# A change to a kernel

A Trainium2 kernel in Tile for eight cores. Each change is traced through the code before it is run; then its result is given, and at the end why.

## The inputs

From the reference program:

~~~python
kernel_name = 'mk_adaln_d1_jaxref_r8_e7a46e'
~~~

The reference program's inputs, by name, type and shape, before any split over the cores:

~~~text
L0_attn_x: bfloat16 [4, 512, 256]
L0_attn_wq: bfloat16 [2048, 256]
L0_attn_wk: bfloat16 [2048, 256]
L0_attn_wv: bfloat16 [2048, 256]
L0_attn_wo: bfloat16 [256, 2048]
L0_attn_q_norm_w: bfloat16 [128]
L0_attn_k_norm_w: bfloat16 [128]
L0_attn_rope_cos: bfloat16 [256, 64]
L0_attn_rope_sin: bfloat16 [256, 64]
L0_ffn_gate_weight: bfloat16 [64, 256]
L0_ffn_Wg: bfloat16 [64, 176, 256]
L0_ffn_Wu: bfloat16 [64, 176, 256]
L0_ffn_Wd: bfloat16 [64, 256, 176]
L0_ffn_Sg: bfloat16 [352, 256]
L0_ffn_Su: bfloat16 [352, 256]
L0_ffn_Sd: bfloat16 [256, 352]
L0_c: bfloat16 [4, 256]
L0_wmod: bfloat16 [256, 1536]
~~~

## The kernel

This version passes the check below. Parts that the changes do not touch are left out, as marked.

~~~python
from contextlib import ExitStack
import numpy as np
import concourse.bass as bass
from concourse import mybir
from concourse.replica_groups import get_cc_xor_peer_info
BF = mybir.dt.bfloat16
F = mybir.dt.float32
H = mybir.dt.float16
R = mybir.dt.float32r
U32 = mybir.dt.uint32
I32 = mybir.dt.int32
ALU = mybir.AluOpType
AF = mybir.ActivationFunctionType
AX = mybir.AxisListType
PSUM = bass.MemoryType.PSUM
DRAM = bass.MemoryType.DRAM
GROUPS = [list(range(8))]
C3 = ("core_a", "core_b", "hbm")
C2 = ("core_a", "core_b")
def input_shard_spec():
    return {
        "L0_attn_x": (C2, None, None),
        "L0_attn_wq": ("hbm", None),
        "L0_attn_wk": ("hbm", None),
        "L0_attn_wv": ("hbm", None),
        "L0_attn_wo": (None, "hbm"),
        "L0_ffn_Wg": (C3, None, None),
        "L0_ffn_Wu": (C3, None, None),
        "L0_ffn_Wd": (C3, None, None),
        "L0_c": (C2, None),
    }
def _tables():
    q = np.arange(768)
    c, e = q % 96, q // 96
    je = np.arange(128)
    ee, jj = je % 8, je // 8
    t = {}
    match = ee[:, None] == e[None, :]
    t["crow"] = np.where(match, c[None, :], -1)
    t["match8"] = (ee[:, None] == np.arange(8)[None, :]) * 1.0
    t["c95"] = np.where(t["match8"] > 0, 95.0, -1.0)
    t["lexcl"] = ((ee[:, None] == ee[None, :]) & (jj[:, None] < jj[None, :])) * 1.0
    selo = np.zeros((128, 6, 128))
    for x in q[c == 95]:
        m, p = divmod(x, 128)
        selo[p, m, ee == e[x]] = 1
    t["selo"] = selo
    t["mask16"] = (jj[:, None] == np.arange(16)[None, :]) * 1.0
    f = {}
    f["is95"] = (c.reshape(6, 128).T == 95) * 4096.0
    f["mb"] = (je[:, None] >= 80) * 1.0
    f["ms"] = (je[:, None] >= 32) * 1.0
    eq = e.reshape(6, 128).T
    et = np.zeros((128, 6, 120))
    for m in range(6):
        et[np.arange(128), m, 56 + eq[:, m]] = 1
    rows = np.concatenate([np.arange(2048), c])[None]
# ... lines 58 to 63 left out
def kernel(tc, ins, outs):
    nc = tc.nc
    V, A, G, T, S = nc.vector, nc.scalar, nc.gpsimd, nc.tensor, nc.sync
    I = {k.replace("L0_attn_", "").replace("L0_ffn_", "").replace("L0_", ""): v[:] for k, v in ins.items()}
# ... lines 68 to 78 left out
    with ExitStack() as top:
        P = top.enter_context(tc.sbuf_pool(name="P", bufs=1))
        DR = top.enter_context(tc.tile_pool(name="DR", bufs=1, space=DRAM))
        def sb(shape, dt, name):
            return P.tile(shape, dt, name=name)
        PX = top.enter_context(tc.sbuf_pool(name="PX", bufs=2))
        att = ExitStack()
        W = att.enter_context(tc.sbuf_pool(name="W", bufs=1))
        x_sb = W.tile([128, 4, 256], BF, name="x_sb")
        x_r = x_d.rearrange("(j p) d -> p j d", p=128)
        S.dma_start(out=x_sb[:], in_=x_r)
# ... lines 90 to 93 left out
        def load_T(w):
            wT[w] = W.tile([128, 2, 1024], BF, name=w + "T")
            S.dma_start_transpose(wT[w][:], I[w])
# ... lines 97 to 99 left out
        S.dma_start(out=wmod[:, :, 0:512], in_=wm_d[:, :, 0:512])
        load_T("wq")
        cs = sb([8, 2, 64], BF, "cs")
        S.dma_start(out=cs[:, 0, :], in_=I["rope_cos"][bass.ds(half * 8, 8), :])
        S.dma_start(out=cs[:, 1, :], in_=I["rope_sin"][bass.ds(half * 8, 8), :])
        qk = sb([8, 2, 128], BF, "qk")
        S.dma_start(out=qk[:, 0, :], in_=I["q_norm_w"].unsqueeze(0).broadcast_to([8, 128]))
        S.dma_start(out=qk[:, 1, :], in_=I["k_norm_w"].unsqueeze(0).broadcast_to([8, 128]))
        load_T("wv")
        woT = W.tile([128, 8, 256], BF, name="woT")
        S.dma_start_transpose(woT[:], I["wo"])
        S.dma_start(out=wmod[:, :, 512:1536], in_=wm_d[:, :, 512:1536])
        x_own = sb([128, 2, 256], BF, "x_own")
        S.dma_start(out=x_own[:], in_=x_d[bass.ds(half * 256, 256), :].rearrange("(j p) d -> p j d", p=128))
        gaten = sb([64, 256], BF, "gaten")
        S.dma_start(out=gaten[:], in_=I["gate_weight"])
# ... lines 116 to 129 left out
        S.dma_start(out=hc[:], in_=hcat[:])
        hv, o = {}, 0
# ... lines 132 to 135 left out
        S.dma_start(out=fc[:], in_=fcat[:])
        fv, o = {}, 0
# ... lines 138 to 141 left out
        S.dma_start(out=rowc[:], in_=rows_d[:].broadcast_to([128, 2816]))
        iot, cthr = rowc[:, 0:2048], rowc[:, 2048:2816]
        esel = sb([128, 6, 64], H, "esel")
        S.dma_start(out=esel[:], in_=etc_d[:, :, bass.ds(56 - pid * 8, 64)])
        idf = sb([128, 128], F, "idf")
# ... lines 147 to 150 left out
        idh = sb([128, 128], H, "idh")
# ... lines 152 to 158 left out
        jnk = sb([128, 1], F, "jnk")
        onesm = sb([128, 128], H, "onesm")
        G.memset(onesm[:], 1.0)
        c128 = sb([128, 2], H, "c128")
        G.memset(c128[:], 128.0)
        mean_ = sb([128, 128], F, "mean_")
        G.memset(mean_[:], 1.0 / 256)
        selk = sb([32, 16], R, "selk")
        V.tensor_tensor(selk[:], idf[0:32, 0:16], idf[0:32, 16:32], op=ALU.add)
        ones2 = sb([128, 2], H, "ones2")
        V.tensor_copy(ones2[:], onesm[:, 0:2])
        cT = sb([128, 2], F, "cT")
        scf = sb([128, 2], F, "scf")
        sc = sb([128, 2], H, "sc")
        modc = sb([128, 12], F, "modc")
# ... lines 174 to 176 left out
        ga = sb([128, 256], F, "ga")
        sbr, cbr = sb([128, 256], H, "sbr"), sb([128, 256], H, "cbr")
        gTc = sb([128, 2, 64], F, "gTc")
        crow64 = sb([128, 64], F, "crow64")
        gcol = sb([128, 8], F, "gcol")
        part = sb([128, 4, 256], H, "part")
        def gsign(E, out, in_, tmp):
            E.tensor_scalar(tmp, in_, 0.0, 2.0, op0=ALU.is_ge, op1=ALU.mult)
            E.tensor_scalar(tmp, tmp, 1.0, None, op0=ALU.subtract)
            E.tensor_tensor(out, in_, tmp, op=ALU.mult)
            E.tensor_scalar(out, out, 0.25, None, op0=ALU.max)
            E.tensor_tensor(out, out, tmp, op=ALU.mult)
        with att as st:
            W2 = st.enter_context(tc.sbuf_pool(name="W2", bufs=2))
            pA = st.enter_context(tc.tile_pool(name="pA", bufs=1, space=PSUM))
            pB = st.enter_context(tc.tile_pool(name="pB", bufs=2, space=PSUM))
            pC = st.enter_context(tc.tile_pool(name="pC", bufs=3, space=PSUM))
            pD = st.enter_context(tc.tile_pool(name="pD", bufs=2, space=PSUM))
            ET = mybir.EngineType
            st.enter_context(tc.manual_schedule(engines={ET.PE, ET.Activation, ET.DVE, ET.Pool}))
            st1 = W.tile([128, 4, 6], F, name="st1")
            mv1 = W.tile([128, 4, 2], F, name="mv1")
            rs1 = W.tile([128, 4], F, name="rs1")
            xn = W.tile([128, 4, 256], F, name="xn")
            wR = {w: W.tile([128, 2, 1024], R, name=w + "R") for w in ("wk", "wq")}
            hT = W.tile([128, 2, 512], R, name="hT")
            hT16 = W.tile([128, 2, 512], H, name="hT16")
            wjunk = W.tile([128, 512], BF, name="wjunk")
# ... lines 205 to 219 left out
            pj = pB.tile([128, 512], F, name="pj", tag="b")
            for _ in range(11):
                T.matmul(pj[:], lhsT=wjunk[:, 0:128], rhs=wjunk[:], start=True, stop=True)
            pts = [pC.tile([128, 512], F, name="pt", tag="c") for _ in range(2)]
            for j in range(4):
# ... lines 225 to 227 left out
                if j == 1:
                    pm = pD.tile([128, 4], F, name="pm", tag="a")
# ... lines 230 to 237 left out
            vt = W.tile([128, 4, 8, 130], H, name="vt")
            V.memset(vt[:, :, :, 128:130], 1.0)
            oT = W.tile([128, 8, 512], H, name="oT")
            epsb = W.tile([128, 1], F, name="epsb")
            V.memset(epsb[:], 1e-6)
            def proj(p, w, h):
                for k in range(2):
                    T.matmul(p, lhsT=wR[w][:, k, h * 128 : h * 128 + 128], rhs=hT[:, k, :], start=k == 0, stop=k == 1)
            def kproj(h):
                pk[h] = pC.tile([128, 512], F, name="pk", tag="c")
                proj(pk[h][:], "wk", h)
                sqk[h] = W2.tile([128, 512], H, name="sqk", tag="sqk", bufs=3)
                A.activation(sqk[h][:], pk[h][:], AF.Square)
            def knorm(h):
                ssb[h] = pD.tile([128, 512], F, name="ssb", tag="a")
                T.matmul(ssb[h][:], lhsT=onesm[:], rhs=sqk[h][:], start=True, stop=True)
                rb = W2.tile([128, 512], F, name="rb", tag="rb", bufs=3)
                A.activation(rb[:], ssb[h][:], AF.Abs_reciprocal_sqrt, bias=epsb[:], scale=1.0 / 128)
                kT[h] = W2.tile([128, 512], R, name="kT", tag="kT", bufs=8)
                V.scalar_tensor_tensor(kT[h][:], pk[h][:], gcol[:, h : h + 1], rb[:], op0=ALU.mult, op1=ALU.mult)
            def qproj(h, ev):
                pq = pB.tile([128, 512], F, name="pq", tag="b")
                proj(pq[:], "wq", h)
                qT[h] = W2.tile([128, 512], R, name="qT", tag="qT", bufs=4)
                (A.copy if ev is A else V.tensor_copy)(qT[h][:], pq[:])
                sqq[h] = PX.tile([128, 512], H, name="sqq", tag="sqq")
                G.tensor_tensor(sqq[h][:], qT[h][:].bitcast(F), qT[h][:].bitcast(F), op=ALU.mult)
            def qnorm(h):
                pss = pA.tile([128, 4], F, name="pss", tag="s")
                for i in range(4):
                    T.matmul(pss[:, i : i + 1], lhsT=sqq[h][:, i * 128 : i * 128 + 128], rhs=onesm[:, 0:1], start=True, stop=True)
                rq[h] = W.tile([128, 4], F, name=f"rq{h}")
                V.tensor_scalar(rq[h][:], pss[:], 1.0 / 128, 1e-6, op0=ALU.mult, op1=ALU.add)
                G.tensor_tensor(rq[h][:], rq[h][:], mh[:, 0:4], op=ALU.pow)
            def gcols():
                csq = W.tile([8, 2, 64], F, name="csq")
                V.tensor_tensor(csq[:], cs[:], cs[:], op=ALU.mult)
                cs2 = W.tile([8, 64], F, name="cs2")
                V.tensor_tensor(cs2[:], csq[:, 0, :], csq[:, 1, :], op=ALU.add)
                qkw = W.tile([8, 128], F, name="qkw")
# ... lines 278 to 282 left out
                pg = pD.tile([128, 8], F, name="pg", tag="a")
                T.transpose(pg[:], qkw[:], idf[0:8, 0:8])
                V.tensor_copy(gcol[:], pg[:])
            def vproj(j, n, ev):
                pp = pB.tile([128, 512], F, name="pp", tag="b")
                for k in range(2):
                    T.matmul(pp[:], lhsT=hT16[:, k, j * 128 : j * 128 + 128], rhs=wT["wv"][:, k, n * 512 : n * 512 + 512], start=k == 0, stop=k == 1)
                (A.copy if ev is A else V.tensor_copy)(vt[:, j, n * 4 : n * 4 + 4, 0:128], pp[:].rearrange("p (h d) -> p h d", d=128))
            pws = []
            def wo_(hs, ts=range(4)):
                for i in ts:
                    for h in hs:
                        T.matmul(pws[i][:], lhsT=oT[:, h, i * 128 : i * 128 + 128], rhs=woT[:, h, :], start=h == 0, stop=h == 7)
            blk = lambda i: i * (i + 1) // 2 * 128
            att_ = {}
            def scores(h):
                tnh = W2.tile([128, 1280], F, name="tnh", tag="tnh", bufs=3)
                att_[h] = {"tnh": tnh}
                p3 = pC.tile([128, 512], F, name="psc", tag="c")
                p2 = pC.tile([128, 512], F, name="psc", tag="c")
                p1 = pC.tile([128, 512], F, name="psc", tag="c")
                att_[h]["psc"] = ((3, p3[:]), (2, p2[:, 0:384]), (1, p1[:, 0:256]), (0, p2[:, 384:512]))
                for i, dst in att_[h]["psc"]:
                    n = (i + 1) * 128
                    T.matmul(dst, lhsT=qT[h][:, i * 128 : i * 128 + 128], rhs=kT[h][:, 0:n], start=True, stop=True)
            def tanhs(h):
                tnh = att_[h]["tnh"]
                for i, dst in att_[h]["psc"]:
                    n = (i + 1) * 128
                    A.activation(tnh[:, blk(i) : blk(i) + n], dst, AF.Tanh, scale=rq[h][:, i : i + 1])
            def masks(h):
                tnh = att_[h]["tnh"]
                B = lambda i, j: tnh[:, blk(i) + j * 128 : blk(i) + j * 128 + 128]
                for i in (3, 2, 1, 0):
                    dg = B(i, i)
                    G.affine_select(dg, dg, pattern=[[-1, 128]], compare_op=ALU.is_ge, fill=-1e4, base=0, channel_multiplier=1)
            def maxes(h):
                mx = W2.tile([128, 4], F, name="mx", tag="mx")
                nmx = W2.tile([128, 4], F, name="nmx", tag="nmx")
                att_[h]["nmx"] = nmx
                for i in (3, 2, 1, 0):
                    V.tensor_reduce(mx[:, i : i + 1], att_[h]["tnh"][:, blk(i) : blk(i + 1)], axis=AX.X, op=ALU.max)
                V.tensor_scalar(nmx[:], mx[:], -50.0, None, op0=ALU.mult)
            def exps(h):
                pr_ = W2.tile([128, 1280], H, name="pr_", tag="pr_")
                att_[h]["pr"] = pr_
                for i in (3, 2, 1, 0):
                    n = (i + 1) * 128
                    A.activation(pr_[:, blk(i) : blk(i) + n], att_[h]["tnh"][:, blk(i) : blk(i) + n], AF.Exp, scale=50.0, bias=att_[h]["nmx"][:, i : i + 1])
            SP_ = ((1, (3, 10)), (0, (0, 3)))
            def ptrans(h):
                pT = W2.tile([128, 1280], H, name="pT", tag="pT")
                att_[h]["pT"] = pT
                for u, (a, b) in SP_:
                    ptp = pD.tile([128, 1024], H, name="ptp", tag="a")
                    for n in range(a, b):
                        T.transpose(ptp[:, (n - a) * 128 : (n - a) * 128 + 128], att_[h]["pr"][:, n * 128 : n * 128 + 128], idh[:])
                    (A.copy if h == 7 and u == 0 else V.tensor_copy)(pT[:, a * 128 : b * 128], ptp[:, 0 : (b - a) * 128])
            def av(h, mm=True, ev=True):
                if mm:
                    av_mm(h)
                if ev:
                    av_ev(h)
            def av_mm(h):
                att_[h]["po"] = {}
                pT = att_[h]["pT"]
                for u, _ in SP_:
                    po = pB.tile([128, 2, 130], F, name="po", tag="b")
                    att_[h]["po"][u] = po
                    for i in (2 * u, 2 * u + 1):
                        for j in range(i + 1):
                            T.matmul(po[:, i % 2, :], lhsT=pT[:, blk(i) + j * 128 : blk(i) + j * 128 + 128], rhs=vt[:, j, h, :], start=j == 0, stop=j == i)
            def av_ev(h):
                on = W2.tile([128, 4, 128], H, name="on", tag="on")
                rinv = W2.tile([128, 4], F, name="rinv", tag="rinv")
                att_[h]["on"] = on
                for u, _ in SP_:
                    po = att_[h]["po"][u]
                    V.reciprocal(rinv[:, 2 * u : 2 * u + 2], po[:, :, 128])
                    V.tensor_tensor(on[:, 2 * u : 2 * u + 2, :], po[:, :, 0:128], rinv[:, 2 * u : 2 * u + 2].unsqueeze(2).broadcast_to([128, 2, 128]), op=ALU.mult)
            def otrans(h, ev):
                pot = pD.tile([128, 512], H, name="pot", tag="a")
                for i in range(4):
                    T.transpose(pot[:, i * 128 : i * 128 + 128], att_[h]["on"][:, i, :], idh[:])
                (A.copy if ev is A else V.tensor_copy)(oT[:, h, :], pot[:])
            scb = W.tile([128, 2, 128], H, name="scb")
            gatef = W.tile([64, 256], F, name="gatef")
            gTr = W.tile([128, 2, 64], F, name="gTr")
            gTs = W.tile([128, 2, 64], F, name="gTs")
            def mods_cols():
                pm2 = pB.tile([128, 8], F, name="pm2", tag="b")
                for i in range(4, 12):
                    for k in range(2):
                        T.matmul(pm2[:, i - 4 : i - 3], lhsT=wmod[:, k, i * 128 : i * 128 + 128], rhs=sc[:, k : k + 1], start=k == 0, stop=k == 1)
                V.tensor_copy(modc[:, 4:12], pm2[:])
            def mods_row(i, dst):
                pmr = pB.tile([128, 256], F, name="pmr", tag="b")
                for k in range(2):
                    T.matmul(pmr[:], lhsT=scb[:, k, :], rhs=wmod[:, k, i * 256 : i * 256 + 256], start=k == 0, stop=k == 1)
                V.tensor_scalar(dst[:], pmr[:], 1.0 if i == 4 else 0.0, None, op0=ALU.add)
            def gates():
                pgt = pB.tile([128, 2, 64], F, name="pgt", tag="b")
                for k in range(2):
                    T.transpose(pgt[:, k, :], gatef[:, k * 128 : k * 128 + 128], idf[0:64, 0:64])
                V.tensor_copy(gTr[:], pgt[:])
            def signs():
                G.tensor_scalar(modc[:, 8:10], modc[:, 8:10], 1.0, None, op0=ALU.add)
                for k in range(2):
                    G.tensor_scalar(gTs[:, k, :], gTr[:, k, :], modc[:, 8 + k : 9 + k], None, op0=ALU.mult)
                gsign(G, gac[:], modc[:, 4:6], gtc[:])
                gsign(G, gbc[:], modc[:, 10:12], gtc[:])
            def gates2():
                pga = pB.tile([128, 256], F, name="pga", tag="b")
                for k in range(2):
                    T.matmul(pga[:, k * 128 : k * 128 + 128], lhsT=gac[:, k : k + 1].broadcast_to([128, 128]), rhs=idf[:], start=True, stop=True)
                V.tensor_copy(ga[:], pga[:])
                pmn = pB.tile([128, 2, 64], F, name="pmn", tag="b")
                for k in range(2):
                    T.matmul(pmn[:, 0, :], lhsT=mean_[:], rhs=gTs[:, k, :], start=k == 0, stop=k == 1)
                for k in range(2):
                    T.matmul(pmn[:, 1, :], lhsT=modc[:, 6 + k : 7 + k].broadcast_to([128, 128]), rhs=gTr[:, k, :], start=k == 0, stop=k == 1)
                V.tensor_tensor(gTc[:], gTs[:], pmn[:, 0:1, :].broadcast_to([128, 2, 64]), op=ALU.subtract)
                V.tensor_copy(crow64[:], pmn[:, 1, :])
            for k in range(2):
                G.tensor_copy(hT16[:, k, :], hT[:, k, :].bitcast(F))
            G.tensor_copy(scb[:], sc[:].unsqueeze(2).broadcast_to([128, 2, 128]))
            gcols()
            kproj(0)
# ... lines 411 to 435 left out
            def open_wo():
                pws.extend(p_.tile([128, 256], F, name="pw_", tag=t_) for p_, t_ in ((pC, "c"), (pC, "c"), (pC, "c"), (pA, "s")))
# ... lines 438 to 468 left out
            open_wo()
            wo_(range(5))
            exps(6)
            maxes(7)
            av_ev(5)
            otrans(5, V)
            ptrans(6)
            gates2()
            av(6)
            exps(7)
            wo_([5])
            otrans(6, V)
            ptrans(7)
            wo_([6])
            pos = []
            on = W2.tile([128, 4, 128], H, name="on", tag="on")
            rinv = W2.tile([128, 4], F, name="rinv", tag="rinv")
            pT = att_[7]["pT"]
            for u in (1, 0):
                po = pB.tile([128, 2, 130], F, name="po", tag="b")
                pos.append(po)
                for i in (2 * u, 2 * u + 1):
                    for j in range(i + 1):
                        T.matmul(po[:, i % 2, :], lhsT=pT[:, blk(i) + j * 128 : blk(i) + j * 128 + 128], rhs=vt[:, j, 7, :], start=j == 0, stop=j == i)
                V.reciprocal(rinv[:, 2 * u : 2 * u + 2], po[:, :, 128])
                V.tensor_scalar(on[:, 2 * u, :], po[:, 0, 0:128], rinv[:, 2 * u : 2 * u + 1], None, op0=ALU.mult)
                A.activation(on[:, 2 * u + 1, :], po[:, 1, 0:128], AF.Copy, scale=rinv[:, 2 * u + 1 : 2 * u + 2])
            A.activation(jnk[:], eps5[:], AF.Abs_reciprocal_sqrt)
            for u in (1, 0):
                pot = pD.tile([128, 256], H, name="pot", tag="a")
                for i in range(2):
                    T.transpose(pot[:, i * 128 : i * 128 + 128], on[:, 2 * u + i, :], idh[:])
                V.tensor_copy(oT[:, 7, u * 256 : u * 256 + 256], pot[:])
                for i in (2 * u, 2 * u + 1):
                    wo_([7], (i,))
                for i in (2 * u, 2 * u + 1):
                    V.tensor_tensor(part[:, i, :], pws[i][:], ga[:], op=ALU.mult)
        recv = PX.tile([128, 512], H, name="recv", tag="sqq")[:].rearrange("p (j d) -> p j d", j=2)
        with tc.collective(replica_groups=GROUPS, shared_outs=[recv], sems=1, stream="pair") as cc:
            for arm in tc.SwitchCoreId(engines=[mybir.EngineType.Pool], n=128):
                r = arm.logical % 8
                peer = get_cc_xor_peer_info(arm.logical, 1)
# ... lines 511 to 517 left out
        Z = top.enter_context(tc.sbuf_pool(name="Z", bufs=1))
        x1T = Z.tile([128, 2, 256], F, name="x1T")
        h2w = Z.tile([128, 2, 320], H, name="h2w")
        wenc = Z.tile([128, 8, 2, 8], F, name="wenc")
        w8 = Z.tile([128, 16, 8], F, name="w8")
        hbuf = DR.tile([2048, 320], H, name="hbuf")
        h2T = Z.tile([128, 2, 256], H, name="h2T")
        sact = Z.tile([128, 3, 256], H, name="sact")
        with ExitStack() as st:
            X = st.enter_context(tc.sbuf_pool(name="X", bufs=1))
            pA = st.enter_context(tc.tile_pool(name="qA", bufs=3, space=PSUM))
            pB = st.enter_context(tc.tile_pool(name="qB", bufs=3, space=PSUM))
            ET = mybir.EngineType
            with tc.manual_schedule(engines={ET.PE, ET.Activation, ET.DVE}):
                xp = X.tile([128, 2, 256], F, name="xp")
                V.tensor_tensor(xp[:], x_own[:], part[:, bass.ds(vhalf * 2, 2), :], op=ALU.add)
                px = [pA.tile([128, 256], F, name="px", tag="a") for _ in range(2)]
                for k in range(2):
# ... lines 536 to 544 left out
                x1 = X.tile([128, 2, 256], F, name="x1")
                st2 = X.tile([128, 2, 6], F, name="st2")
                mv2 = X.tile([128, 2, 2], F, name="mv2")
# ... lines 548 to 553 left out
                rs2 = X.tile([128, 2], F, name="rs2")
                A.activation(rs2[:], mv2[:, :, 1], AF.Abs_reciprocal_sqrt, bias=eps5[:])
                A.activation(jnk[:], eps5[:], AF.Exp)
                plg = pB.tile([128, 2, 64], F, name="plg", tag="b")
# ... lines 558 to 560 left out
                lg = X.tile([128, 2, 64], F, name="lg")
                for j in range(2):
                    V.scalar_tensor_tensor(lg[:, j, :], plg[:, j, :], rs2[:, j : j + 1], crow64[:], op0=ALU.mult, op1=ALU.add)
                gm = X.tile([128, 2, 8], F, name="gm")
                t8 = X.tile([128, 2, 8], F, name="t8")
                u8 = X.tile([128, 2, 8], F, name="u8")
                nmx = X.tile([128, 2], F, name="nmx2")
                sel = X.tile([128, 2, 64], F, name="sel")
                ex = X.tile([128, 2, 64], F, name="ex")
                sm = X.tile([128, 2], F, name="sm")
                nb = X.tile([128, 2], F, name="nb")
                xn2 = X.tile([128, 2, 256], H, name="xn2")
                lm = X.tile([128, 2, 64], F, name="lm")
# ... lines 574 to 601 left out
            with tc.collective(replica_groups=GROUPS, shared_outs=[w8[:], hbuf[:]], sems=2) as cc:
# ... lines 603 to 607 left out
                )
                cc.wait_inc(cc.sems[0], 16, acquire=[w8[:]])
                cc.wait_inc(cc.sems[1], 16, acquire=[hbuf[:]])
            ph = pB.tile([128, 2, 256], H, name="ph", tag="b")
            for k in range(2):
# ... lines 613 to 615 left out
            for m, o_ in ((0, 0), (1, 128), (2, 224)):
                pgu = pB.tile([128, 2, 256], F, name="pgu", tag="b")
# ... lines 618 to 620 left out
                sl = X.tile([128, 256], H, name="sl", tag="sl", bufs=2)
                A.activation(sl[:], pgu[:, 0, :], AF.Silu)
                if m == 2:
                    V.scalar_tensor_tensor(sact[:, m, :], sl[:], fv["ms"], pgu[:, 1, :], op0=ALU.mult, op1=ALU.mult)
                else:
                    V.tensor_tensor(sact[:, m, :], sl[:], pgu[:, 1, :], op=ALU.mult)
        ysb = [Z.tile([128, 8, 256], H, name=f"ysb{k}") for k in range(2)]
        with ExitStack() as st:
            Y = st.enter_context(tc.sbuf_pool(name="Y", bufs=1))
            pA = st.enter_context(tc.tile_pool(name="rA", bufs=4, space=PSUM))
            pB = st.enter_context(tc.tile_pool(name="rB", bufs=4, space=PSUM))
            pw8 = pA.tile([128, 128], F, name="pw8", tag="a")
            T.transpose(pw8[:], w8[:].rearrange("p j e -> p (j e)"), idf[:])
            mT = Y.tile([128, 128], H, name="mT")
            V.tensor_scalar(mT[:], pw8[:], 0.0, None, op0=ALU.is_gt)
            cum = Y.tile([128, 128], H, name="cum")
            V.tensor_tensor_scan(cum[:], onesm[:], mT[:], 0.0, ALU.mult, ALU.add)
            tot = cum[:, 127:128]
            pof = pA.tile([128, 12], F, name="pof", tag="a")
            T.matmul(pof[:, 0:1], lhsT=hv["lexcl"], rhs=tot, start=True, stop=True)
            T.matmul(pof[:, 2:10], lhsT=tot.broadcast_to([128, 128]), rhs=hv["match8"], start=True, stop=True)
            of = Y.tile([128, 10], F, name="of")
            V.tensor_copy(of[:, 0:1], pof[:, 0:1])
            V.tensor_copy(of[:, 2:10], pof[:, 2:10])
            oin = Y.tile([128, 1], F, name="oin")
            V.tensor_tensor(oin[:], of[:, 0:1], tot, op=ALU.add)
            t95 = Y.tile([128, 8], F, name="t95")
            V.tensor_tensor(t95[:], hv["match8"], of[:, 2:10], op=ALU.mult)
            V.scalar_tensor_tensor(hv["crow"].rearrange("p (e c) -> p e c", c=96)[:, :, 95], t95[:], -1.0, hv["c95"], op0=ALU.add, op1=ALU.max)
            V.tensor_scalar(cthr.rearrange("p (e c) -> p e c", c=96)[:, :, 95], of[:, 2:10], 1.0, 95.0, op0=ALU.subtract, op1=ALU.max)
            gpos = Y.tile([128, 128], H, name="gpos")
            gneg = Y.tile([128, 128], H, name="gneg")
            V.tensor_scalar(gpos[:], cum[:], of[:, 0:1], None, op0=ALU.add)
            V.tensor_scalar(gneg[:], gpos[:], -1.0, None, op0=ALU.mult)
            aex = Y.tile([128, 768], H, name="aex")
            ain = Y.tile([128, 768], H, name="ain")
            V.tensor_scalar(aex[:], hv["crow"], of[:, 0:1], None, op0=ALU.is_ge)
            V.tensor_scalar(ain[:], hv["crow"], oin[:, 0:1], None, op0=ALU.is_ge)
            le = Y.tile([128, 768], H, name="le")
            ptk = pA.tile([128, 6], F, name="ptk", tag="a")
            for u in range(2):
                us = slice(u * 384, u * 384 + 384)
                pM = pB.tile([128, 384], F, name="pM", tag="b")
                T.matmul(pM[:], lhsT=gpos[:], rhs=aex[:, us], start=True, stop=False)
                T.matmul(pM[:], lhsT=gneg[:], rhs=ain[:, us], start=False, stop=True)
                V.tensor_tensor(le[:, us], pM[:], cthr[:, us], op=ALU.is_le)
                for m in range(3 * u, 3 * u + 3):
                    T.matmul(ptk[:, m : m + 1], lhsT=ain[:, m * 128 : m * 128 + 128], rhs=c128[:, 0:1], start=True, stop=False)
                    T.matmul(ptk[:, m : m + 1], lhsT=le[:, m * 128 : m * 128 + 128], rhs=onesm[:, 0:1], start=False, stop=True)
            idx = Y.tile([128, 6], U32, name="idx")
            V.tensor_scalar(idx[:], ptk[:], 2047.0, None, op0=ALU.min)
            tokc = Y.tile([128, 6], F, name="tokc")
            V.tensor_tensor(tokc[:], ptk[:], fv["is95"], op=ALU.add)
            rows = Y.tile([128, 6, 320], H, name="rows")
            for m in range(6):
                G.indirect_dma_start(rows[:, m, :], None, hbuf[:], bass.IndirectOffsetOnAxis(ap=idx[:, m : m + 1], axis=0))
            comb = Y.tile([128, 6, 2048], H, name="comb")
            for m in range(6):
                V.tensor_scalar(comb[:, m, :], iot, tokc[:, m : m + 1], None, op0=ALU.is_equal)
            wov = Y.tile([128, 128], H, name="wov")
            V.tensor_scalar(wov[:], pw8[:], 1.0, None, op0=ALU.subtract)
            ovm = Y.tile([128, 128], H, name="ovm")
            V.tensor_scalar(ovm[:], gpos[:], 96.0, None, op0=ALU.is_ge)
            V.tensor_tensor(ovm[:], ovm[:], mT[:], op=ALU.mult)
            V.tensor_tensor(wov[:], wov[:], ovm[:], op=ALU.mult)
            wox = Y.tile([128, 16, 128], H, name="wox")
            V.tensor_tensor(wox[:], wov[:].unsqueeze(1).broadcast_to([128, 16, 128]), hv["mask16"].unsqueeze(2).broadcast_to([128, 16, 128]), op=ALU.mult)
            bufT = Y.tile([128, 2, 768], H, name="bufT")
            wsl = Y.tile([128, 6, 64], F, name="wsl")
            wq_ = Y.tile([128, 6], F, name="wq_")
            ap = [Y.tile([128, 2, 3, 2, 128], H, name=f"ap{g}") for g in range(2)]
            for g in range(2):
                G.memset(ap[g][:], 0.0)
            osb = Y.tile([128, 6, 256], H, name="osb")
            for g in range(2):
                for k in range(2):
                    p_ = pA.tile([128, 384], H, name="pbt", tag="a")
                    for mm in range(3):
                        T.transpose(p_[:, mm * 128 : mm * 128 + 128], rows[:, g * 3 + mm, k * 128 : k * 128 + 128], idh[:])
                    (A.copy if k else V.tensor_copy)(bufT[:, k, g * 384 : g * 384 + 384], p_[:])
                ms = slice(3 * g, 3 * g + 3)
                V.tensor_tensor(wsl[:, ms, :], rows[:, ms, 256:320], esel[:, ms, :], op=ALU.mult)
                V.tensor_reduce(wq_[:, ms], wsl[:, ms, :], axis=AX.X, op=ALU.add)
                V.scalar_tensor_tensor(wq_[:, ms], fv["is95"][:, ms], 1.0 / 4096, wq_[:, ms], op0=ALU.mult, op1=ALU.max)
                for kc in range(2):
                    pz = []
                    for wt in (wgT, wuT):
                        p0 = pB.tile([128, 384], F, name="p0", tag="b")
# ... lines 709 to 716 left out
                    sl = Y.tile([128, 384], H, name="sl2", tag="sl2", bufs=2)
# ... lines 718 to 728 left out
                for mm in range(3):
                    po = pA.tile([128, 256], F, name="pout", tag="a")
                    for n, (kc, q) in enumerate(((0, 0), (0, 1), (1, 0), (1, 1))):
                        T.matmul(po[:], lhsT=ap[g][:, kc, mm, q, :], rhs=wdT[:, kc, (g * 4 + mm + q) * 256 : (g * 4 + mm + q) * 256 + 256], start=n == 0, stop=n == 3)
                    m = g * 3 + mm
                    A.activation(osb[:, m, :], po[:], AF.Copy, scale=wq_[:, m : m + 1])
            po95 = pA.tile([128, 256], F, name="po95", tag="a")
            for m in range(6):
                T.matmul(po95[:], lhsT=hv["selo"][:, m * 128 : m * 128 + 128], rhs=osb[:, m, :], start=m == 0, stop=m == 5)
            r95 = Y.tile([128, 256], H, name="r95")
            V.tensor_copy(r95[:], po95[:])
            woxf = wox[:].rearrange("p j t -> p (j t)")
            for k in range(2):
                for n in range(4):
                    py = pB.tile([128, 512], F, name="py", tag="b")
                    for m in range(6):
                        T.matmul(py[:], lhsT=osb[:, m, k * 128 : k * 128 + 128], rhs=comb[:, m, n * 512 : n * 512 + 512], start=m == 0, stop=False)
                    T.matmul(py[:], lhsT=r95[:, k * 128 : k * 128 + 128], rhs=woxf[:, n * 512 : n * 512 + 512], start=False, stop=True)
                    (A.copy if n % 2 else V.tensor_copy)(ysb[k][:, 2 * n : 2 * n + 2, :].rearrange("p s t -> p (s t)"), py[:])
        yr = [Z.tile([128, 8, 256], H, name=f"yr{k}") for k in range(2)]
        finT = Z.tile([128, 2, 256], BF, name="finT")
        fin = Z.tile([128, 2, 2, 128], BF, name="fin")
        fall = [Z.tile([128, 8, 256], BF, name=f"fall{j}") for j in range(2)]
        with tc.tile_pool(name="sA", bufs=2, space=PSUM) as pA:
# ... lines 753 to 757 left out
            pfT = pA.tile([128, 2, 2, 128], BF, name="pfT", tag="t")
            for k in range(2):
                pf = pA.tile([128, 256], F, name="pf", tag="f")
# ... lines 761 to 778 left out
~~~

## The check

Each version is built for the chip and then run in the instruction-level simulator with its race detector on. The run must end, and the outputs must be finite and agree with the reference within bounds. A version can fail by a data race, a semaphore race, a deadlock, NaN or inf, wrong values, a read of memory that it has not written, or a refusal by the build. The simulator fills memory that was never written with NaN and refuses most reads of bytes that still belong to an earlier tile. Tile gives a tile its slot at its first write; tiles of one tag take their slots in the order in which the code first writes them, while other ready work may be reordered; a deadlock over slots is found when the kernel is built.

## Change 1, to the kernel above

~~~diff
--- before.py
+++ after.py
@@ -40,12 +40,6 @@
     t["match8"] = (ee[:, None] == np.arange(8)[None, :]) * 1.0
     t["c95"] = np.where(t["match8"] > 0, 95.0, -1.0)
     t["lexcl"] = ((ee[:, None] == ee[None, :]) & (jj[:, None] < jj[None, :])) * 1.0
-    selo = np.zeros((128, 6, 128))
-    for x in q[c == 95]:
-        m, p = divmod(x, 128)
-        selo[p, m, ee == e[x]] = 1
-    t["selo"] = selo
-    t["mask16"] = (jj[:, None] == np.arange(16)[None, :]) * 1.0
     f = {}
     f["is95"] = (c.reshape(6, 128).T == 95) * 4096.0
     f["mb"] = (je[:, None] >= 80) * 1.0
@@ -160,7 +154,7 @@
         onesm = sb([128, 128], H, "onesm")
         G.memset(onesm[:], 1.0)
         c128 = sb([128, 2], H, "c128")
-        G.memset(c128[:], 128.0)
+        G.memset(c128[:], -128.0)
         mean_ = sb([128, 128], F, "mean_")
         G.memset(mean_[:], 1.0 / 256)
         selk = sb([32, 16], R, "selk")
@@ -330,19 +324,20 @@
                     n = (i + 1) * 128
                     A.activation(pr_[:, blk(i) : blk(i) + n], att_[h]["tnh"][:, blk(i) : blk(i) + n], AF.Exp, scale=50.0, bias=att_[h]["nmx"][:, i : i + 1])
             SP_ = ((1, (3, 10)), (0, (0, 3)))
-            def ptrans(h):
-                pT = W2.tile([128, 1280], H, name="pT", tag="pT")
-                att_[h]["pT"] = pT
+            def ptrans(h, us=(1, 0)):
+                if us[0] == 1:
+                    att_[h]["pT"] = W2.tile([128, 1280], H, name="pT", tag="pT")
+                pT = att_[h]["pT"]
                 for u, (a, b) in SP_:
+                    if u not in us:
+                        continue
                     ptp = pD.tile([128, 1024], H, name="ptp", tag="a")
                     for n in range(a, b):
                         T.transpose(ptp[:, (n - a) * 128 : (n - a) * 128 + 128], att_[h]["pr"][:, n * 128 : n * 128 + 128], idh[:])
                     (A.copy if h == 7 and u == 0 else V.tensor_copy)(pT[:, a * 128 : b * 128], ptp[:, 0 : (b - a) * 128])
-            def av(h, mm=True, ev=True):
-                if mm:
-                    av_mm(h)
-                if ev:
-                    av_ev(h)
+            def av(h):
+                av_mm(h)
+                av_ev(h)
             def av_mm(h):
                 att_[h]["po"] = {}
                 pT = att_[h]["pT"]
@@ -352,14 +347,18 @@
                     for i in (2 * u, 2 * u + 1):
                         for j in range(i + 1):
                             T.matmul(po[:, i % 2, :], lhsT=pT[:, blk(i) + j * 128 : blk(i) + j * 128 + 128], rhs=vt[:, j, h, :], start=j == 0, stop=j == i)
-            def av_ev(h):
+            def av_ev(h, split=False):
                 on = W2.tile([128, 4, 128], H, name="on", tag="on")
                 rinv = W2.tile([128, 4], F, name="rinv", tag="rinv")
                 att_[h]["on"] = on
                 for u, _ in SP_:
                     po = att_[h]["po"][u]
                     V.reciprocal(rinv[:, 2 * u : 2 * u + 2], po[:, :, 128])
-                    V.tensor_tensor(on[:, 2 * u : 2 * u + 2, :], po[:, :, 0:128], rinv[:, 2 * u : 2 * u + 2].unsqueeze(2).broadcast_to([128, 2, 128]), op=ALU.mult)
+                    if split:
+                        V.tensor_scalar(on[:, 2 * u, :], po[:, 0, 0:128], rinv[:, 2 * u : 2 * u + 1], None, op0=ALU.mult)
+                        A.activation(on[:, 2 * u + 1, :], po[:, 1, 0:128], AF.Copy, scale=rinv[:, 2 * u + 1 : 2 * u + 2])
+                    else:
+                        V.tensor_tensor(on[:, 2 * u : 2 * u + 2, :], po[:, :, 0:128], rinv[:, 2 * u : 2 * u + 2].unsqueeze(2).broadcast_to([128, 2, 128]), op=ALU.mult)
             def otrans(h, ev):
                 pot = pD.tile([128, 512], H, name="pot", tag="a")
                 for i in range(4):
@@ -391,18 +390,18 @@
                     G.tensor_scalar(gTs[:, k, :], gTr[:, k, :], modc[:, 8 + k : 9 + k], None, op0=ALU.mult)
                 gsign(G, gac[:], modc[:, 4:6], gtc[:])
                 gsign(G, gbc[:], modc[:, 10:12], gtc[:])
+            pg2 = []
             def gates2():
-                pga = pB.tile([128, 256], F, name="pga", tag="b")
+                pga = pD.tile([128, 384], F, name="pga", tag="a")
+                pg2.append(pga)
                 for k in range(2):
                     T.matmul(pga[:, k * 128 : k * 128 + 128], lhsT=gac[:, k : k + 1].broadcast_to([128, 128]), rhs=idf[:], start=True, stop=True)
-                V.tensor_copy(ga[:], pga[:])
-                pmn = pB.tile([128, 2, 64], F, name="pmn", tag="b")
-                for k in range(2):
-                    T.matmul(pmn[:, 0, :], lhsT=mean_[:], rhs=gTs[:, k, :], start=k == 0, stop=k == 1)
-                for k in range(2):
-                    T.matmul(pmn[:, 1, :], lhsT=modc[:, 6 + k : 7 + k].broadcast_to([128, 128]), rhs=gTr[:, k, :], start=k == 0, stop=k == 1)
-                V.tensor_tensor(gTc[:], gTs[:], pmn[:, 0:1, :].broadcast_to([128, 2, 64]), op=ALU.subtract)
-                V.tensor_copy(crow64[:], pmn[:, 1, :])
+                A.copy(ga[:], pga[:, 0:256])
+                for k in range(2):
+                    T.matmul(pga[:, 256:320], lhsT=mean_[:], rhs=gTs[:, k, :], start=k == 0, stop=k == 1)
+                for k in range(2):
+                    T.matmul(pga[:, 320:384], lhsT=modc[:, 6 + k : 7 + k].broadcast_to([128, 128]), rhs=gTr[:, k, :], start=k == 0, stop=k == 1)
+                A.copy(crow64[:], pga[:, 320:384])
             for k in range(2):
                 G.tensor_copy(hT16[:, k, :], hT[:, k, :].bitcast(F))
             G.tensor_copy(scb[:], sc[:].unsqueeze(2).broadcast_to([128, 2, 128]))
@@ -473,36 +472,29 @@
             av_ev(5)
             otrans(5, V)
             ptrans(6)
+            exps(7)
+            ptrans(7, (1,))
+            av_mm(6)
+            ptrans(7, (0,))
+            wo_([5])
+            av_ev(6, True)
+            av_mm(7)
+            otrans(6, A)
             gates2()
-            av(6)
-            exps(7)
-            wo_([5])
-            otrans(6, V)
-            ptrans(7)
-            wo_([6])
-            pos = []
-            on = W2.tile([128, 4, 128], H, name="on", tag="on")
-            rinv = W2.tile([128, 4], F, name="rinv", tag="rinv")
-            pT = att_[7]["pT"]
-            for u in (1, 0):
-                po = pB.tile([128, 2, 130], F, name="po", tag="b")
-                pos.append(po)
-                for i in (2 * u, 2 * u + 1):
-                    for j in range(i + 1):
-                        T.matmul(po[:, i % 2, :], lhsT=pT[:, blk(i) + j * 128 : blk(i) + j * 128 + 128], rhs=vt[:, j, 7, :], start=j == 0, stop=j == i)
-                V.reciprocal(rinv[:, 2 * u : 2 * u + 2], po[:, :, 128])
-                V.tensor_scalar(on[:, 2 * u, :], po[:, 0, 0:128], rinv[:, 2 * u : 2 * u + 1], None, op0=ALU.mult)
-                A.activation(on[:, 2 * u + 1, :], po[:, 1, 0:128], AF.Copy, scale=rinv[:, 2 * u + 1 : 2 * u + 2])
+            av_ev(7, True)
             A.activation(jnk[:], eps5[:], AF.Abs_reciprocal_sqrt)
             for u in (1, 0):
                 pot = pD.tile([128, 256], H, name="pot", tag="a")
                 for i in range(2):
-                    T.transpose(pot[:, i * 128 : i * 128 + 128], on[:, 2 * u + i, :], idh[:])
+                    T.transpose(pot[:, i * 128 : i * 128 + 128], att_[7]["on"][:, 2 * u + i, :], idh[:])
                 V.tensor_copy(oT[:, 7, u * 256 : u * 256 + 256], pot[:])
+                if u:
+                    wo_([6])
                 for i in (2 * u, 2 * u + 1):
                     wo_([7], (i,))
                 for i in (2 * u, 2 * u + 1):
                     V.tensor_tensor(part[:, i, :], pws[i][:], ga[:], op=ALU.mult)
+            V.tensor_tensor(gTc[:], gTs[:], pg2[0][:, 256:320].unsqueeze(1).broadcast_to([128, 2, 64]), op=ALU.subtract)
         recv = PX.tile([128, 512], H, name="recv", tag="sqq")[:].rearrange("p (j d) -> p j d", j=2)
         with tc.collective(replica_groups=GROUPS, shared_outs=[recv], sems=1, stream="pair") as cc:
             for arm in tc.SwitchCoreId(engines=[mybir.EngineType.Pool], n=128):
@@ -523,6 +515,9 @@
         hbuf = DR.tile([2048, 320], H, name="hbuf")
         h2T = Z.tile([128, 2, 256], H, name="h2T")
         sact = Z.tile([128, 3, 256], H, name="sact")
+        ap = [Z.tile([128, 2, 3, 2, 128], H, name=f"ap{g}") for g in range(2)]
+        for g in range(2):
+            G.memset(ap[g][:], 0.0)
         with ExitStack() as st:
             X = st.enter_context(tc.sbuf_pool(name="X", bufs=1))
             pA = st.enter_context(tc.tile_pool(name="qA", bufs=3, space=PSUM))
@@ -629,68 +624,68 @@
             Y = st.enter_context(tc.sbuf_pool(name="Y", bufs=1))
             pA = st.enter_context(tc.tile_pool(name="rA", bufs=4, space=PSUM))
             pB = st.enter_context(tc.tile_pool(name="rB", bufs=4, space=PSUM))
-            pw8 = pA.tile([128, 128], F, name="pw8", tag="a")
-            T.transpose(pw8[:], w8[:].rearrange("p j e -> p (j e)"), idf[:])
-            mT = Y.tile([128, 128], H, name="mT")
-            V.tensor_scalar(mT[:], pw8[:], 0.0, None, op0=ALU.is_gt)
-            cum = Y.tile([128, 128], H, name="cum")
-            V.tensor_tensor_scan(cum[:], onesm[:], mT[:], 0.0, ALU.mult, ALU.add)
-            tot = cum[:, 127:128]
-            pof = pA.tile([128, 12], F, name="pof", tag="a")
-            T.matmul(pof[:, 0:1], lhsT=hv["lexcl"], rhs=tot, start=True, stop=True)
-            T.matmul(pof[:, 2:10], lhsT=tot.broadcast_to([128, 128]), rhs=hv["match8"], start=True, stop=True)
-            of = Y.tile([128, 10], F, name="of")
-            V.tensor_copy(of[:, 0:1], pof[:, 0:1])
-            V.tensor_copy(of[:, 2:10], pof[:, 2:10])
-            oin = Y.tile([128, 1], F, name="oin")
-            V.tensor_tensor(oin[:], of[:, 0:1], tot, op=ALU.add)
-            t95 = Y.tile([128, 8], F, name="t95")
-            V.tensor_tensor(t95[:], hv["match8"], of[:, 2:10], op=ALU.mult)
-            V.scalar_tensor_tensor(hv["crow"].rearrange("p (e c) -> p e c", c=96)[:, :, 95], t95[:], -1.0, hv["c95"], op0=ALU.add, op1=ALU.max)
-            V.tensor_scalar(cthr.rearrange("p (e c) -> p e c", c=96)[:, :, 95], of[:, 2:10], 1.0, 95.0, op0=ALU.subtract, op1=ALU.max)
-            gpos = Y.tile([128, 128], H, name="gpos")
-            gneg = Y.tile([128, 128], H, name="gneg")
-            V.tensor_scalar(gpos[:], cum[:], of[:, 0:1], None, op0=ALU.add)
-            V.tensor_scalar(gneg[:], gpos[:], -1.0, None, op0=ALU.mult)
-            aex = Y.tile([128, 768], H, name="aex")
-            ain = Y.tile([128, 768], H, name="ain")
-            V.tensor_scalar(aex[:], hv["crow"], of[:, 0:1], None, op0=ALU.is_ge)
-            V.tensor_scalar(ain[:], hv["crow"], oin[:, 0:1], None, op0=ALU.is_ge)
-            le = Y.tile([128, 768], H, name="le")
-            ptk = pA.tile([128, 6], F, name="ptk", tag="a")
-            for u in range(2):
-                us = slice(u * 384, u * 384 + 384)
-                pM = pB.tile([128, 384], F, name="pM", tag="b")
-                T.matmul(pM[:], lhsT=gpos[:], rhs=aex[:, us], start=True, stop=False)
-                T.matmul(pM[:], lhsT=gneg[:], rhs=ain[:, us], start=False, stop=True)
-                V.tensor_tensor(le[:, us], pM[:], cthr[:, us], op=ALU.is_le)
-                for m in range(3 * u, 3 * u + 3):
-                    T.matmul(ptk[:, m : m + 1], lhsT=ain[:, m * 128 : m * 128 + 128], rhs=c128[:, 0:1], start=True, stop=False)
-                    T.matmul(ptk[:, m : m + 1], lhsT=le[:, m * 128 : m * 128 + 128], rhs=onesm[:, 0:1], start=False, stop=True)
-            idx = Y.tile([128, 6], U32, name="idx")
-            V.tensor_scalar(idx[:], ptk[:], 2047.0, None, op0=ALU.min)
-            tokc = Y.tile([128, 6], F, name="tokc")
-            V.tensor_tensor(tokc[:], ptk[:], fv["is95"], op=ALU.add)
             rows = Y.tile([128, 6, 320], H, name="rows")
-            for m in range(6):
-                G.indirect_dma_start(rows[:, m, :], None, hbuf[:], bass.IndirectOffsetOnAxis(ap=idx[:, m : m + 1], axis=0))
             comb = Y.tile([128, 6, 2048], H, name="comb")
-            for m in range(6):
-                V.tensor_scalar(comb[:, m, :], iot, tokc[:, m : m + 1], None, op0=ALU.is_equal)
-            wov = Y.tile([128, 128], H, name="wov")
-            V.tensor_scalar(wov[:], pw8[:], 1.0, None, op0=ALU.subtract)
-            ovm = Y.tile([128, 128], H, name="ovm")
-            V.tensor_scalar(ovm[:], gpos[:], 96.0, None, op0=ALU.is_ge)
-            V.tensor_tensor(ovm[:], ovm[:], mT[:], op=ALU.mult)
-            V.tensor_tensor(wov[:], wov[:], ovm[:], op=ALU.mult)
-            wox = Y.tile([128, 16, 128], H, name="wox")
-            V.tensor_tensor(wox[:], wov[:].unsqueeze(1).broadcast_to([128, 16, 128]), hv["mask16"].unsqueeze(2).broadcast_to([128, 16, 128]), op=ALU.mult)
+            with tc.manual_schedule(engines={ET.PE, ET.DVE, ET.Pool}):
+                pw8 = pA.tile([128, 128], F, name="pw8", tag="a")
+                T.transpose(pw8[:], w8[:].rearrange("p j e -> p (j e)"), idf[:])
+                mT = Y.tile([128, 128], H, name="mT")
+                V.tensor_scalar(mT[:], pw8[:], 0.0, None, op0=ALU.is_gt)
+                cum = Y.tile([128, 128], H, name="cum")
+                V.tensor_tensor_scan(cum[:], onesm[:], mT[:], 0.0, ALU.mult, ALU.add)
+                tot = cum[:, 127:128]
+                pof = pA.tile([128, 12], F, name="pof", tag="a")
+                T.matmul(pof[:, 0:1], lhsT=hv["lexcl"], rhs=tot, start=True, stop=True)
+                T.matmul(pof[:, 2:10], lhsT=tot.broadcast_to([128, 128]), rhs=hv["match8"], start=True, stop=True)
+                oin = Y.tile([128, 1], F, name="oin")
+                V.tensor_tensor(oin[:], pof[:, 0:1], tot, op=ALU.add)
+                gpos = Y.tile([128, 128], H, name="gpos")
+                V.tensor_scalar(gpos[:], cum[:], pof[:, 0:1], None, op0=ALU.add)
+                t95 = Y.tile([128, 8], F, name="t95")
+                V.tensor_tensor(t95[:], hv["match8"], pof[:, 2:10], op=ALU.mult)
+                V.tensor_scalar(cthr.rearrange("p (e c) -> p e c", c=96)[:, :, 95], pof[:, 2:10], 1.0, 95.0, op0=ALU.subtract, op1=ALU.max)
+                V.scalar_tensor_tensor(hv["crow"].rearrange("p (e c) -> p e c", c=96)[:, :, 95], t95[:], -1.0, hv["c95"], op0=ALU.add, op1=ALU.max)
+                aex = Y.tile([128, 768], H, name="aex")
+                ain = Y.tile([128, 768], H, name="ain")
+                le = Y.tile([128, 768], H, name="le")
+                ptk = [pA.tile([128, 3], F, name="ptk", tag="a") for _ in range(2)]
+                idx = Y.tile([128, 6], U32, name="idx")
+                tokc = Y.tile([128, 6], F, name="tokc")
+                pM = []
+                for u in range(2):
+                    us = slice(u * 384, u * 384 + 384)
+                    V.tensor_scalar(aex[:, us], hv["crow"][:, us], pof[:, 0:1], None, op0=ALU.is_ge)
+                    V.tensor_scalar(ain[:, us], hv["crow"][:, us], oin[:, 0:1], -1.0, op0=ALU.is_ge, op1=ALU.mult)
+                    pM.append(pB.tile([128, 384], F, name="pM", tag="b"))
+                    T.matmul(pM[u][:], lhsT=gpos[:], rhs=aex[:, us], start=True, stop=False)
+                    T.matmul(pM[u][:], lhsT=gpos[:], rhs=ain[:, us], start=False, stop=True)
+                for u in range(2):
+                    us = slice(u * 384, u * 384 + 384)
+                    V.tensor_tensor(le[:, us], pM[u][:], cthr[:, us], op=ALU.is_le)
+                    for mm in range(3):
+                        ms = slice((3 * u + mm) * 128, (3 * u + mm) * 128 + 128)
+                        T.matmul(ptk[u][:, mm : mm + 1], lhsT=ain[:, ms], rhs=c128[:, 0:1], start=True, stop=False)
+                        T.matmul(ptk[u][:, mm : mm + 1], lhsT=le[:, ms], rhs=onesm[:, 0:1], start=False, stop=True)
+                for u in range(2):
+                    V.tensor_scalar(idx[:, 3 * u : 3 * u + 3], ptk[u][:], 2047.0, None, op0=ALU.min)
+                for m in range(6):
+                    G.indirect_dma_start(rows[:, m, :], None, hbuf[:], bass.IndirectOffsetOnAxis(ap=idx[:, m : m + 1], axis=0))
+                for u in range(2):
+                    V.tensor_tensor(tokc[:, 3 * u : 3 * u + 3], ptk[u][:], fv["is95"][:, 3 * u : 3 * u + 3], op=ALU.add)
+                wov = Y.tile([128, 128], H, name="wov")
+                V.tensor_scalar(wov[:], pw8[:], 1.0, None, op0=ALU.subtract)
+                ovm = Y.tile([128, 128], H, name="ovm")
+                V.tensor_scalar(ovm[:], gpos[:], 96.0, None, op0=ALU.is_ge)
+                V.tensor_tensor(ovm[:], ovm[:], mT[:], op=ALU.mult)
+                V.tensor_tensor(wov[:], wov[:], ovm[:], op=ALU.mult)
+                for m in range(6):
+                    V.tensor_scalar(comb[:, m, :], iot, tokc[:, m : m + 1], None, op0=ALU.is_equal)
+            for e in range(8):
+                m, p = divmod(96 * e + 95, 128)
+                S.dma_start(out=comb[p : p + 1, m, :].rearrange("p (j t) -> p j t", t=128), in_=wov[e:128:8, :])
             bufT = Y.tile([128, 2, 768], H, name="bufT")
             wsl = Y.tile([128, 6, 64], F, name="wsl")
             wq_ = Y.tile([128, 6], F, name="wq_")
-            ap = [Y.tile([128, 2, 3, 2, 128], H, name=f"ap{g}") for g in range(2)]
-            for g in range(2):
-                G.memset(ap[g][:], 0.0)
             osb = Y.tile([128, 6, 256], H, name="osb")
             for g in range(2):
                 for k in range(2):
@@ -732,18 +727,11 @@
                         T.matmul(po[:], lhsT=ap[g][:, kc, mm, q, :], rhs=wdT[:, kc, (g * 4 + mm + q) * 256 : (g * 4 + mm + q) * 256 + 256], start=n == 0, stop=n == 3)
                     m = g * 3 + mm
                     A.activation(osb[:, m, :], po[:], AF.Copy, scale=wq_[:, m : m + 1])
-            po95 = pA.tile([128, 256], F, name="po95", tag="a")
-            for m in range(6):
-                T.matmul(po95[:], lhsT=hv["selo"][:, m * 128 : m * 128 + 128], rhs=osb[:, m, :], start=m == 0, stop=m == 5)
-            r95 = Y.tile([128, 256], H, name="r95")
-            V.tensor_copy(r95[:], po95[:])
-            woxf = wox[:].rearrange("p j t -> p (j t)")
             for k in range(2):
                 for n in range(4):
                     py = pB.tile([128, 512], F, name="py", tag="b")
                     for m in range(6):
-                        T.matmul(py[:], lhsT=osb[:, m, k * 128 : k * 128 + 128], rhs=comb[:, m, n * 512 : n * 512 + 512], start=m == 0, stop=False)
-                    T.matmul(py[:], lhsT=r95[:, k * 128 : k * 128 + 128], rhs=woxf[:, n * 512 : n * 512 + 512], start=False, stop=True)
+                        T.matmul(py[:], lhsT=osb[:, m, k * 128 : k * 128 + 128], rhs=comb[:, m, n * 512 : n * 512 + 512], start=m == 0, stop=m == 5)
                     (A.copy if n % 2 else V.tensor_copy)(ysb[k][:, 2 * n : 2 * n + 2, :].rearrange("p s t -> p (s t)"), py[:])
         yr = [Z.tile([128, 8, 256], H, name=f"yr{k}") for k in range(2)]
         finT = Z.tile([128, 2, 256], BF, name="finT")
~~~

### Trace

1. Hunks in order.
   - `_tables` loses `selo` and `mask16`.
   - `c128` becomes -128.0.
   - `ptrans` gains `us`, so its halves can be issued apart.
   - `av` is a plain pair, and `av_ev` gains `split`.
   - `gates2` moves from two pB tiles to one pD tile `pga` [128, 384], evacuated by ACT. Its third read, for `gTc`, moves to the end of the phase.
   - The tail order for heads 6 and 7 is rewritten.
   - `ap` moves from Y to Z with its memsets.
   - The routing block gets a manual schedule for PE, DVE and Pool. `of`, `gneg` and `wox` go, `ain` becomes negative, and `ptk` is split in two.
   - Eight DMAs write overflow rows into `comb`.
   - `po95`, `r95` and the closing matmul of `py` go.

2. Tables. The printed uses `hv["selo"]` and `hv["mask16"]` are both removed. The packing and slicing of `hcat` are in left-out lines, so nothing is concluded there. `crow`, `match8`, `c95` and `lexcl` remain in `t`.

3. `ptrans` halves. For head 7, `us=(1,)` creates `att_[7]["pT"]` and writes blocks 3 to 9 by DVE. `us=(0,)` reuses that tile and writes blocks 0 to 2 with `A.copy`. Blocks 0 to 9 cover all 1280 columns. `exps(7)` now comes before `ptrans(7, (1,))`, and `maxes(7)` before that, so `pr` and `nmx` exist. `pr_` and `pT` have two buffers each, holding heads 6 and 7; the readers of head 5's `pT` come before `av_ev(5)`.

4. Can the fixed engine orders block each other?
   - PE: ptrans 6, ptrans 7 u=1, av_mm 6, ptrans 7 u=0, wo 5, av_mm 7, otrans 6, gates2, the two `pot`.
   - DVE: copies of ptrans 6 and 7 u=1, av_ev 6, av_ev 7, then `oT` and `part`.
   - ACT: exps 6, exps 7, copy of ptrans 7 u=0, av_ev 6, copy of otrans 6, the two copies of gates2, av_ev 7.

   av_mm 7 needs both pB slots back. Their readers in av_ev 6 wait only on av_mm 6, and on ACT they precede the otrans 6 copy. ACT's wait for otrans 6 is met after av_mm 7, which needs nothing later on ACT. No cycle appears here.

5. The pD slots (two, tag "a"). The first writes run: ptp7 u=1, ptp7 u=0, pot6, pga, pot u=1, pot u=0. pot6 and pga follow the two ptp copies. pot u=1 follows the ACT copy of pot6. At pot u=0, is a slot free? `pga` is still live, because its last read is `V.tensor_tensor(gTc[:], gTs[:], pg2[0][:, 256:320]...)`. On DVE that read stands after `part` for u=0, which needs pot u=0. If slots rotated strictly, pot u=0 would wait for pga and close a cycle. Tile takes slots from a free pool, however. pot u=1 is freed by `V.tensor_copy(oT[:, 7, 256:512], pot[:])`, which waits only on its two transposes. So pot u=0 takes the slot of pot u=1 while pga keeps the other. The free pool breaks the cycle, though this is the narrowest place of the tail.

6. Accumulation in `pga`: 384 fp32 is 1536 bytes, one bank. Columns 0:128 and 128:256 are single matmuls. 256:320 then completes its k=0 and k=1 before 320:384 starts. The Trainium skill's PSUM page says a `first_mm` clears written-bits over the whole bank but not data. Every earlier group is closed by then, so values survive. ACT's read of 0:256 and PE's next write share the bank; Tile serializes same-bank accesses of two engines. `gTc` has one PSUM tensor input, broadcast from [128, 1, 64]. `ga` and `crow64` are fully written by ACT.

7. Tail of `wo_`. `open_wo` holds three pC tiles and the pA one. The order is heads 0 to 4, 5, 6 (under `if u`, once), then 7 by rows. start falls on h=0 and stop on h=7, with nothing missing or doubled. `oT[:, 6]` comes from the ACT otrans before it. The transposes for head 7 read `att_[7]["on"]`: `split` writes on[:, 2] and on[:, 3], then on[:, 0] and on[:, 1], so all four are written.

8. `ap`: 2·2·3·2·128 bytes = 3072 each, 6144 in all. It moves from Y to Z and so is also live during X. Y's own phase does not grow, as `wox` (4096) and others leave it. Y holds `comb` at 24576 bytes alone, against the small printed tiles of X. The full sum cannot be formed. The memsets still precede the writes of `ap`.

9. Routing arithmetic. `ain` is now -1 or 0, and `c128` is -128, so the product is +128 as before. `pM` is gpos·aex + gpos·(-is_ge), the former gneg form. A search for another printed use of `ain` or `c128` finds only these. `cthr` and `crow` column 95 are written before `aex`, `ain` and `le` read them.

10. PSUM operands: `oin`, `t95` and `cthr` take one PSUM tensor each. `gpos` and `aex` take `pof[:, 0:1]` as pointer scalar; the PSUM page says pointer scalars do not count against the single PSUM input. `ain` has an fp32 pointer plus an immediate. All are legal on VectorE.

11. `ptk`: u=0 serves m=0..2 and u=1 serves m=3..5. Each column is start then stop in sequence. At u=1, mm=2 the slice is 640:768, the last block. `idx` and `tokc` are filled 0:3 and 3:6, before the gathers and `comb` respectively. rA holds pw8, pof and two ptk, exactly four. The later `pbt` waits for pw8, whose last read `wov` is in the DVE stream and waits on no `pbt`.

12. Overflow rows. Row 96e+95: e=0 gives (m 0, p 95), e=3 gives (2, 127), e=7 gives (5, 127). Formerly `selo` picked that row of `osb` for every partition with ee=e, and `wox` laid wov[8j+e, t] on token 128j+t. Now comb[p, m, 128j+t] receives wov[e+8j, t]. Source `wov[e:128:8, :]` starts at e, steps 8 and has 16 rows in order of j, so the sum is identical. `is95` puts `tokc` above 4096, so the row held zeros before.

13. Is that DMA ordered and legal? `comb[:, m]` is written by DVE, then by the DMA, then read by PE; Tile tracks both overlaps. Both sides are fp16, so HWDGE casts nothing. The destination keeps one partition in dim 0 with later dims inside the row; the source steps partitions in dim 0 only. The DMA page's partition rule is met on both sides. The destination is [1, 16, 128] and the source [16, 128]: equal element counts of 2048, differing by a size-1 dim. No printed line shows whether the builder demands equal rank, so a doubt stays.

14. `py` now stops at m=5. Six matmuls with start at 0 form a complete group, and all of `comb` and `osb` are written.

15. Weighing. No printed line gives a wrong value or an unwritten read. The riskiest access is the late read of `pga` in pD, closed by the free slot of pot u=1 after its `oT` copy. The rank difference of the row DMAs comes next. The forecast is that the version passes, with a slot deadlock as the chief alternative, then a refusal by the build.

Verdict before the run: it passes the check (chance of passing: 72 in 100).

### Result

The version passed the check.

## Why change 1 passed

A near version deadlocked:

~~~text
concourse.bass_interp.DeadlockException: Deadlock detected!
Tile pga_1206 (needed by I-1207, InstMatmult from kernel.py::398) is waiting for a slot of tag 'b' of pool 'pB' (bufs=2); all of that tag's slots are held by po_1188, po_1196.
If the tiles on a line above must be live at the same time, raise bufs= for their tag or give some of them another tag.
Core 0, ins I-1208, InstMatmult from kernel.py::398 deadlocked waiting for instruction I-1207, InstMatmult from kernel.py::398 to start in instruction I-1208
Core 0, ins I-1209, InstTensorCopy from kernel.py::399 deadlocked waiting for instruction I-1207, InstMatmult from kernel.py::398 to complete in instruction I-1209
[cut]
~~~

From that version to this one:

~~~diff
--- before.py
+++ after.py
@@ -393,5 +393,5 @@
             pg2 = []
             def gates2():
-                pga = pB.tile([128, 384], F, name="pga", tag="b")
+                pga = pD.tile([128, 384], F, name="pga", tag="a")
                 pg2.append(pga)
                 for k in range(2):
@@ -483,5 +483,4 @@
             gates2()
             av_ev(7, True)
-            wo_([6])
             A.activation(jnk[:], eps5[:], AF.Abs_reciprocal_sqrt)
             for u in (1, 0):
@@ -490,4 +489,6 @@
                     T.transpose(pot[:, i * 128 : i * 128 + 128], att_[7]["on"][:, 2 * u + i, :], idh[:])
                 V.tensor_copy(oT[:, 7, u * 256 : u * 256 + 256], pot[:])
+                if u:
+                    wo_([6])
                 for i in (2 * u, 2 * u + 1):
                     wo_([7], (i,))
~~~

The place most easily broken is the slot of `pga`. When `gates2()` runs, `av_mm(7)` has taken both slots of `pB` (`bufs=2`) for head 7's two `po` tiles. Their last readers stand in `av_ev(7, True)`, written after `gates2()`. Part of `av_ev` is `A.activation(on[:, 2 * u + 1, :], ...)` on the Activation engine, whose order the manual schedule fixes behind `A.copy(ga[:], pga[:, 0:256])`.

With `pga` in `pB` the ring closes: the matmuls into `pga` wait for a slot, the slot waits for `av_ev(7)`, and its activation waits behind the copy of `pga`. The message names tag 'b' of `pB`, held by po_1188 and po_1196, and I-1209 waiting on I-1207. That I-1209 is the `A.copy` is likely. The rest of the ring is traced from the code, since the message is cut.

`pga = pD.tile([128, 384], F, name="pga", tag="a")` breaks it. In `pD` the tiles before it are freed by `A.copy` or `V.tensor_copy` calls that stand earlier. `pga` then stays live until the closing `gTc` read, but the second slot suffices: `pot` of u=1 is freed by its copy to `oT`, and `pot` of u=0 takes it. The rule, slots held until the last access (for the two `po` tiles a read), fits the message and the code. The move of `wo_([6])` plays no part in the ring.

On a chip. No chip run of this version is shown, and a pass in the simulator leaves that open.

The trace in hindsight. Steps 4 and 5 decided it: no cycle in the engine orders, and one `pD` slot serving both late `pot` tiles. They did not state that `pB` would have deadlocked.

Step 11 is false in "The later `pbt` waits for `pw8`": of the four `rA` slots, that of `pof` has its last read in the `aex` line of u=1 (`ain` reads `oin`), before `wov` reads `pw8`, so a slot can come free sooner.

The result settles step 13's doubt: the builder takes the [1, 16, 128] destination with the [16, 128] source. It also settles that the space in step 8 fits. Steps 2, 3 (head 5's `pT` readers) and 8 leaned on left-out lines.

To carry over. When a tile moves between PSUM pools under a manual schedule, list who holds that tag's slots at its first write, and check that for at least one of them no last reader stands behind a reader of the new tile on the same engine.
